# A change to a kernel

A Trainium2 kernel in raw Bass. Each change is traced through the code before it is run; then its result is given, and at the end why.

## The inputs

From the reference program:

~~~python
kernel_name = 'mk_adj_resnorm_d4_adj_64_50afb9'
~~~

The reference program's inputs, by name, type and shape:

~~~text
x: float32 [8, 2048, 64]
adj: int32 [8, 2048, 2048]
L0_gnn_W: float32 [64, 64]
L0_gnn_a: float32 [128]
L0_gnn_W_res: float32 [64, 64]
L0_gnn_gamma: float32 [64]
L0_gnn_beta: float32 [64]
L1_gnn_W1: float32 [64, 64]
L1_gnn_b1: float32 [64]
L1_gnn_a1: float32 [64]
L1_gnn_ba1: float32 [1]
L1_gnn_a2: float32 [64]
L1_gnn_ba2: float32 [1]
L2_gnn_Wv: float32 [4, 64, 64]
L2_gnn_bv: float32 [4, 64]
L2_gnn_Wq: float32 [4, 64, 64]
L2_gnn_bq: float32 [4, 64]
L2_gnn_Wk: float32 [4, 64, 64]
L2_gnn_bk: float32 [4, 64]
L3_gnn_beta: float32 [1]
L3_gnn_bias: float32 [1]
~~~

## The kernel

This version passes the check below. Parts that the changes do not touch are left out, as marked.

~~~python
from contextlib import ExitStack
import concourse.bass as bass
from concourse import mybir
F32 = mybir.dt.float32
BF16 = mybir.dt.bfloat16
I32 = mybir.dt.int32
ALU = mybir.AluOpType
ACT = mybir.ActivationFunctionType
AX = mybir.AxisListType.X
P = 128
BANK = 512
NO_EDGE = 9.0e15
LOWEST = -3.0e38
GAT_SLOPE = 0.2
COL_SLOPE = 0.01
EPS = 1e-5
HEADS = 4
def build(nc, x, adj, w0, w0_t, a0, gamma, beta, w1, w1_t, b1, a1, ba1, a2, ba2,
          wv, bv, wq, bq, wk, bk, cos_beta, cos_bias, out):
    B, N, D = x.shape
    T = N // P
    GROUP = BANK // P
    G = T // GROUP
    HALF = N // 2
    C = HEADS * D
    assert D * 2 == P and T == GROUP * G and N == 4 * BANK
    ctx = ExitStack()
    with ctx:
        def sb(name, shape, dt=F32):
            return ctx.enter_context(nc.sbuf_tensor(name, shape, dt))
# ... lines 31 to 37 stand in the diff
        q_hh = sb("q_hh", [P, N], BF16)
        q_mm = sb("q_mm", [P, N], BF16)
        q_hl = sb("q_hl", [P, N], BF16)
        k_hm = sb("k_hm", [P, N], BF16)
        k_lh = sb("k_lh", [P, N], BF16)
        values = sb("values", [P, T, C])
# ... lines 44 to 55 stand in the diff
        norms = sb("norms", [P, T])
        ident = sb("ident", [P, P])
        ident_b = sb("ident_b", [P, P], BF16)
        fold = sb("fold", [P, D])
        ones = sb("ones", [P, P])
        plus_half = sb("plus_half", [P, T])
        w0_sb = sb("w0_sb", [P, 2 * D + 2])
# ... lines 63 to 74 left out
        line_bias = sb("line_bias", [P, 4])
        b1_row = sb("b1_row", [P, D])
        bv_row = sb("bv_row", [P, C])
        gamma_row = sb("gamma_row", [P, D])
        beta_row = sb("beta_row", [P, D])
        bq_col = sb("bq_col", [P, HEADS])
        bk_col = sb("bk_col", [P, HEADS])
# ... lines 82 to 90 stand in the diff
        norm_row = probs[:, 1, :]
        v_norm = folded_in[:, 0:GROUP * D].rearrange("p (s d) -> p s d", s=GROUP)
        recips = relus[:, :, :].rearrange("p a b -> p (a b)").rearrange("p (s n) -> p s n", s=2)
        tmp_a = relus[:, 0, :].rearrange("p (t d) -> p t d", t=T)
        tmp_b = relus[:, 1, :].rearrange("p (t d) -> p t d", t=T)
# ... lines 96 to 102 stand in the diff
        r_shift = sem("r_shift")
        r_probs = sem("r_probs")
        r_turned = sem("r_turned")
        r_evac_dve = sem("r_evac_dve")
        r_evac_act = sem("r_evac_act")
        r_product = sem("r_product")
        r_prod_out = sem("r_prod_out")
        r_folded = sem("r_folded")
# ... lines 111 to 117 stand in the diff
        loads = [
            (w0_sb[0:D, 0:2 * D], w0), (w1_sb[0:D, 0:D], w1), (wv_sb[0:D, :], wv),
            (wq_sb[0:D, :, 0:D], wq), (wq_sb[0:D, :, D:P], wq),
            (wk_sb[0:D, :, 0:D], wk), (wk_sb[0:D, :, D:P], wk),
            (w0t_sb[:, :], w0_t), (w1t_sb[:, :], w1_t),
            (a_cols[:, 0:2], a0), (a_cols[:, 2:3], a1), (a_cols[:, 3:4], a2), (b1_col[:, :], b1.rearrange("a d -> d a")),
            (ba_cols[:, 0:1], ba1.to_broadcast([P, 1])), (ba_cols[:, 1:2], ba2.to_broadcast([P, 1])),
            (b1_row[:, :], b1.to_broadcast([P, D])), (bv_row[:, :], bv.to_broadcast([P, C])),
            (gamma_row[:, :], gamma.to_broadcast([P, D])), (beta_row[:, :], beta.to_broadcast([P, D])),
            (bq_col[0:D, :], bq), (bq_col[D:P, :], bq), (bk_col[0:D, :], bk), (bk_col[D:P, :], bk),
            (cos_cols[:, 0:1], cos_beta.to_broadcast([P, 1])), (cos_cols[:, 1:2], cos_bias.to_broadcast([P, 1])),
        ]
        with nc.Block() as block:
            @block.sync
            def _(sp):
                sp.wait_ge(zeroed, 7)
                for dst, src in loads:
                    sp.dma_start(dst, src).then_inc(landed, 16)
            @block.gpsimd
# ... lines 137 to 145 stand in the diff
                                   pattern=[[-1, P]], channel_multiplier=1).then_inc(made, 1)
            @block.vector
            def _(dve):
                dve.wait_ge(made, 1)
                dve.tensor_copy(ident_b[:], ident[:]).then_inc(made, 1)
                dve.tensor_tensor(fold[:], ident[:, 0:D], ident[:, D:P], ALU.add).then_inc(made, 1)
                dve.wait_ge(landed, 16 * len(loads))
                dve.tensor_copy(b1_wide[:], b1_col[:].to_broadcast([D, P])).then_inc(made, 1)
                dve.tensor_scalar(bq_col[:], bq_col[:], float(D) ** -0.5, None, ALU.mult).then_inc(made, 1)
            @block.tensor
            def _(pe):
                pe.wait_ge(made, 5)
                pe.wait_ge(landed, 16 * len(loads))
                for c, wt in enumerate((w0t_sb, w1t_sb)):
                    pe.matmul(ps[0:D, 2 * c:2 * c + 2], wt[:], a_cols[:, 2 * c:2 * c + 2],
                              start=True, stop=True).then_inc(made, 1)
                for c in range(2):
                    pe.matmul(ps[:, BANK + c:BANK + c + 1], b1_wide[:], a_cols[:, 2 + c:3 + c],
                              start=True, stop=True).then_inc(made, 1)
            @block.scalar
            def _(act):
                act.preload_act_table_set("natural_log_exp_and_others")
                act.wait_ge(made, 9)
                act.activation(w0_sb[0:D, 2 * D:2 * D + 2], ps[0:D, 0:2], ACT.Copy)
                act.activation(w1_sb[0:D, D:D + 2], ps[0:D, 2:4], ACT.Copy)
                for c in range(2):
                    act.activation(line_bias[:, 2 + c:3 + c], ps[:, BANK + c:BANK + c + 1], ACT.Identity,
                                   bias=ba_cols[:, c:c + 1])
        bounds = {}
        def wait_apart(eng, semaphore, value):
            if eng.engine not in bounds:
                bounds[eng.engine] = eng.alloc_register(f"bound_{len(bounds)}")
            bound = bounds[eng.engine]
            eng.reg_mov(bound, value)
            eng.wait_ge(made, 1)
            eng.wait_ge(semaphore, bound)
# ... lines 182 to 184 left out
        def load(b):
            with nc.Block() as block:
                @block.sync
                def _(sp):
                    sp.dma_start(nodes[:], x[b].rearrange("(t p) d -> p t d", p=P)).then_inc(x_landed, 16)
                    rows = adj.rearrange("b (t p) j -> b t p j", p=P)
                    def group(g, first):
                        for s in range(GROUP):
                            if not first:
                                sp.wait_ge(adj_used, b * T + g * GROUP + (s + 1 - GROUP))
                            sp.dma_start(adj_in[:, s, :], rows[b, g * GROUP + s]).then_inc(adj_landed[s], 16)
                    group(0, True)
                    with sp.Fori(1, G) as g:
                        group(g, False)
                @block.vector
                def _(dve):
                    with dve.Fori(0, G) as g:
                        for s in range(GROUP):
                            dve.wait_ge(adj_landed[s], b * (16 * G) + g * 16 + 16)
                            dve.tensor_scalar(mask[:, g * GROUP + s, :], adj_in[:, s, :], 1.0, NO_EDGE,
                                              ALU.subtract, ALU.mult).then_inc(adj_used, 1)
                    wait_apart(dve, x_landed, b * 16 + 16)
# ... lines 207 to 209 left out
        def transpose_nodes(turn):
            with nc.Block() as block:
                @block.gpsimd
                def _(pool):
                    pool.tensor_scalar(twice[:, :, D:P], nodes[:], 1.0, 0.0, ALU.mult, ALU.add).then_inc(doubled, 1)
                @block.vector
                def _(dve):
                    dve.tensor_copy(twice[:, :, 0:D], nodes[:]).then_inc(doubled, 1)
                    for q in (1, 3):
                        dve.wait_ge(xt_ready, turn * 4 + q + 1)
                        dve.tensor_copy(feat_t[:, q * BANK:(q + 1) * BANK], ps[:, q * BANK:(q + 1) * BANK])
                @block.tensor
                def _(pe):
                    pe.wait_ge(doubled, turn * 2 + 2)
                    for t in range(T):
                        mm = pe.transpose(ps[:, t * P:(t + 1) * P], twice[:, t, :], ident[:])
                        if t % 4 == 3:
                            mm.then_inc(xt_ready, 1)
                @block.scalar
                def _(act):
                    for q in (0, 2):
                        act.wait_ge(xt_ready, turn * 4 + q + 1)
                        act.activation(feat_t[:, q * BANK:(q + 1) * BANK], ps[:, q * BANK:(q + 1) * BANK], ACT.Copy)
# ... lines 233 to 236 left out
        def node_operands(turn, layer):
            weights, stride, at = ((w0_sb, 2 * P, 2 * D), (w1_sb, P, D))[layer]
            with nc.Block() as block:
                @block.gpsimd
                def _(pool):
                    zero = line_cols[:, :, :, :].rearrange("p r t c -> p (r t c)").bitcast(F32)
                    pool.memset(zero, 0.0).then_inc(cols_zeroed, 1)
                    wait_apart(pool, cols_zeroed, turn * 3 + 1)
                    pool.memset(line_cols[:, 0, :, 3:6], 1.0).then_inc(cols_zeroed, 1)
                    pool.memset(line_cols[:, 1, :, 0:3], 1.0).then_inc(cols_zeroed, 1)
                @block.tensor
                def _(pe):
                    for t in range(T):
                        mm = pe.matmul(ps[:, t * stride:t * stride + at + 2], feat_t[:, t * P:(t + 1) * P],
                                       weights[:, 0:at + 2], start=True, stop=True)
                    mm.then_inc(v_ready, 1)
                    pe.wait_ge(cols_zeroed, turn * 3 + 3)
                    pe.wait_ge(line_step, turn * 8 + 8)
                    for r in range(2):
                        for t in range(T):
                            mm = pe.transpose(ps[:, r * HALF:(r + 1) * HALF].bitcast(BF16)[:, t * P:(t + 1) * P],
                                              line_cols[:, r, t, :], ident_b[:])
                        mm.then_inc(cols_turned, 1)
                @block.vector
                def _(dve):
                    products = ps[:, 0:T * stride].rearrange("p (t c) -> p t c", t=T)
                    dve.wait_ge(v_ready, turn + 1)
                    for r in range(2):
                        dve.tensor_scalar(line[:, r, :], products[:, :, at + r], line_bias[:, 2 * layer + r:2 * layer + r + 1],
                                          None, ALU.add).then_inc(line_step, 1)
                    if layer == 0:
                        dve.tensor_copy(mixed[:], products[:, :, D:2 * D]).then_inc(line_step, 1)
                        dve.tensor_copy(v_head[:], products[:, :, 0:D])
                    else:
                        dve.tensor_tensor(v_head[:], products[:, :, 0:D], b1_row[:].unsqueeze(1).to_broadcast([P, T, D]),
                                          ALU.add).then_inc(line_step, 1)
                    dve.wait_ge(line_step, turn * 8 + 3)
                    dve.wait_ge(cols_zeroed, turn * 3 + 3)
# ... lines 275 to 277 left out
                    for n in range(2):
                        dve.tensor_copy(line_hi[:], line[:]).then_inc(line_step, 1)
                        dve.wait_ge(line_step, turn * 8 + (4 + 2 * n))
                        parts(n)
                        dve.tensor_tensor(line[:], line[:], line_hi[:], ALU.subtract).then_inc(line_step, 1)
                        dve.wait_ge(line_step, turn * 8 + (5 + 2 * n))
                    dve.tensor_copy(line_cols[:, 0, :, 2], line[:, 0, :])
                    dve.tensor_copy(line_cols[:, 1, :, 5], line[:, 1, :]).then_inc(line_step, 1)
                    wait_apart(dve, cols_turned, turn * 2 + 2)
                    dve.tensor_copy(k_hm[:], ps[:, HALF:N].bitcast(BF16))
                @block.scalar
                def _(act):
                    act.wait_ge(cols_turned, turn * 2 + 1)
                    act.activation(q_hh[:], ps[:, 0:HALF].bitcast(BF16), ACT.Copy)
        values_ready = sem("values_ready")
        def head_values(b):
            with nc.Block() as block:
                @block.tensor
                def _(pe):
                    for t in range(T):
                        mm = pe.matmul(ps[:, t * C:(t + 1) * C], feat_t[:, t * P:(t + 1) * P], wv_sb[:],
                                       start=True, stop=True)
                        if t % 4 == 3:
                            mm.then_inc(values_ready, 1)
                @block.vector
                def _(dve):
                    dve.memset(mixed[:], 0.0)
                    for q in range(4):
                        dve.wait_ge(values_ready, b * 4 + (q + 1))
                        dve.tensor_tensor(values[:, 4 * q:4 * q + 4, :],
                                          ps[:, q * 4 * C:(q + 1) * 4 * C].rearrange("p (t c) -> p t c", t=4),
                                          bv_row[:].unsqueeze(1).to_broadcast([P, 4, C]), ALU.add)
# ... lines 310 to 313 left out
        def split_q_k(dve, base, copied_base, q, k):
            lo, up = slice(0, D), slice(D, P)
# ... lines 316 to 334 left out
        def head_operands(b, h):
            turn = b * HEADS + h
            with nc.Block() as block:
                @block.scalar
                def _(act):
                    act.activation(wq_h[:], wq_sb[:, h, :], ACT.Copy).then_inc(picked, 1)
                    act.activation(wk_h[:], wk_sb[:, h, :], ACT.Copy).then_inc(picked, 1)
                    act.activation(v_head[:], values[:, :, bass.ds(h * D, D)], ACT.Copy)
                    wait_apart(act, qk_ready, turn * 2 + 1)
                    act.activation(lines[:, 0, :], ps[:, 0:N], ACT.Identity, bias=bq_col[:, bass.ds(h, 1)],
                                   scale=float(D) ** -0.5).then_inc(qk_copied, 1)
                    wait_apart(act, qk_ready, turn * 2 + 2)
                    act.activation(lines[:, 1, :], ps[:, N:2 * N], ACT.Identity,
                                   bias=bk_col[:, bass.ds(h, 1)]).then_inc(qk_copied, 1)
                @block.tensor
                def _(pe):
                    for r, w in enumerate((wq_h, wk_h)):
                        pe.wait_ge(picked, turn * 2 + r + 1)
                        for q in range(4):
                            c = r * N + q * BANK
                            mm = pe.matmul(ps[:, c:c + BANK], w[:], feat_t[:, q * BANK:(q + 1) * BANK],
                                           start=True, stop=True)
                        mm.then_inc(qk_ready, 1)
                @block.vector
                def _(dve):
# ... lines 360 to 367 stand in the diff
                    body(g, False, False)
                body(G - 1, False, True)
            with nc.Block() as block:
                @block.tensor
                def _(pe):
                    def scores(g, k, hf, free):
                        if not free:
                            pe.wait_ge(r_scaled, n0 * 2 + g * (2 * GROUP) + (2 * k + hf - 1))
                        tile = g * GROUP + k
                        for q in range(2):
                            col = hf * HALF + q * BANK
                            dst = ps[:, S0 + col:S0 + col + BANK]
                            for n, (a, c) in enumerate(passes):
                                pe.matmul(dst, a[:, bass.ds(tile * P, P)], c[:, col:col + BANK],
                                          start=(n == 0), stop=False)
# ... lines 383 to 522 stand in the diff
        c_recip = sem("c_recip")
        c_cos = sem("c_cos")
        c_scaled = sem("c_scaled")
        c_shift = sem("c_shift")
        c_probs = sem("c_probs")
        c_inv = sem("c_inv")
        c_values = sem("c_values")
# ... lines 530 to 532 left out
        def attention_columns(b, cosine):
            turn = b * 2 + (1 if cosine else 0)
            n0 = turn * T
            UNITS = 4 if cosine else 2
            WIDTH = N // UNITS
            u0 = b * (6 * T) + (2 * T if cosine else 0)
            def groups(eng, body):
                body(0, True, False)
                with eng.Fori(1, G - 1) as g:
                    body(g, False, False)
                body(G - 1, False, True)
            with nc.Block() as block:
                @block.tensor
                def _(pe):
                    def edges(dst, tile, i0, first_in_bank):
                        for u in range(4):
                            mm = pe.matmul(dst[:, u * P:(u + 1) * P], mask[:, i0 + u, bass.ds(tile * P, P)],
                                           ident_b[:], start=(first_in_bank and u == 0),
                                           stop=(u == 3), skip_group_check=True)
                        return mm
                    def scores(g, k, unit, first):
                        tile = g * GROUP + k
                        n = UNITS * k + unit
                        if not (first and n < 2):
                            pe.wait_ge(c_scaled, u0 + g * (UNITS * GROUP) + (n - 1))
                        if cosine:
                            dst = ps[:, S0 + (unit % 2) * BANK:S0 + (unit % 2 + 1) * BANK]
                            for i, (a, c) in enumerate(((q_hh, k_hm), (q_mm, k_hm), (q_hl, k_lh))):
                                pe.matmul(dst, a[:, bass.ds(tile * P, P)], c[:, unit * BANK:(unit + 1) * BANK],
                                          start=(i == 0), stop=(i == 2))
                            at = S0 + HALF + (unit % 2) * BANK
                            mm = edges(ps[:, at:at + BANK], tile, unit * 4, True)
                        else:
                            for q in range(2):
                                col = unit * HALF + q * BANK
                                dst = ps[:, S0 + col:S0 + col + BANK]
                                pe.matmul(dst, q_hh[:, bass.ds(tile * P, P)], k_hm[:, col:col + BANK],
                                          start=True, stop=False, skip_group_check=True)
                                mm = edges(dst, tile, col // P, False)
                        mm.then_inc(c_scores, 1)
                    def product(g, k, banks, first, last):
                        if banks[0] == 0:
                            pe.wait_ge(c_values, n0 + g * GROUP + (k + 1))
                        for bank in banks:
                            for up in range(2):
                                q = 2 * bank + up
                                mm = pe.matmul(ps[up * D:(up + 1) * D, C0 + bank * BANK:C0 + (bank + 1) * BANK],
                                               v_norm[:, k, :], probs_t[:, k, q * BANK:(q + 1) * BANK],
                                               start=first, stop=last)
                        if banks[-1] == 1:
                            mm.then_inc(c_product, 1)
                    def body(g, first, last):
                        for k in range(GROUP):
                            for bank in range(2):
                                for unit in range(bank * UNITS // 2, (bank + 1) * UNITS // 2):
                                    scores(g, k, unit, first)
                                if k >= 2:
                                    product(g, k - 2, (bank,), first and k == 2, False)
                                elif not first:
                                    product(g - 1, k + 2, (bank,), False, False)
# ... lines 593 to 595 left out
                    for c in range(2 * GROUP):
                        if c % GROUP == 0:
                            pe.wait_ge(c_prod_out, turn * 2 + c // GROUP + 1)
                        mm = pe.transpose(ps[:, c * P:(c + 1) * P], halves[:, c * P:(c + 1) * P], ident[:])
                    mm.then_inc(c_folded, 1)
                @block.scalar
                def _(act):
                    def relu(g, k):
                        for hf in range(2):
                            act.wait_ge(c_scores, u0 + g * (2 * GROUP) + (2 * k + hf + 1))
                            act.activation(relus[:, 2 * (k % 2) + hf, :], ps[:, S0 + hf * HALF:S0 + (hf + 1) * HALF],
                                           ACT.Relu, scale=1.0 / COL_SLOPE - 1.0).then_inc(c_relu, 1)
                    def recip(g, k, free):
                        dst = recips[:, k % 2, :]
                        if not free:
                            wait_apart(act, c_cos, b * (4 * T) + g * (4 * GROUP) + (4 * k - 4))
                        act.activation(dst, norm_row, ACT.Ln, bias=cos_cols[:, 1:2],
                                       scale=norms[:, bass.ds(g * GROUP + k, 1)]).then_inc(c_ln, 1)
                        act.wait_ge(c_ln, b * T + g * GROUP + (k + 1))
                        act.activation(dst, dst, ACT.Exp, scale=-1.0).then_inc(c_recip, 1)
                    def exp(g, k):
                        wait_apart(act, c_shift, n0 + g * GROUP + (k + 1))
                        act.activation(probs_t[:, k, :], probs_t[:, k, :], ACT.Exp,
                                       bias=shift[:, k % 2:k % 2 + 1],
                                       accum_out=denom[:, bass.ds(g * GROUP + k, 1)]).then_inc(c_probs, 1)
                    def body(g, first, last):
# ... lines 622 to 634 left out
                    act.wait_ge(c_product, n0 + T)
                    act.activation(halves[:, 0:BANK], ps[:, C0:C0 + BANK], ACT.Copy).then_inc(c_prod_out, 1)
                    act.activation(halves[:, BANK:2 * BANK], ps[:, C0 + BANK:C0 + 2 * BANK], ACT.Copy).then_inc(c_prod_out, 1)
                @block.vector
                def _(dve):
                    def normalize(g, k):
                        tile = g * GROUP + k
                        dve.wait_ge(c_probs, n0 + g * GROUP + (k + 1))
                        dve.reciprocal(inv[:, bass.ds(tile, 1)], denom[:, bass.ds(tile, 1)]).then_inc(c_inv, 1)
                        dve.wait_ge(c_inv, n0 + g * GROUP + (k + 1))
                        dve.tensor_scalar(v_norm[:, k, :], v_head[:, tile, :], inv[:, bass.ds(tile, 1)], None,
                                          ALU.mult).then_inc(c_values, 1)
                    def body(g, first, last):
                        for k in range(GROUP):
                            if not first:
                                dve.wait_ge(c_product, n0 + g * GROUP + (k - 3))
                            for unit in range(UNITS):
                                n = UNITS * k + unit
                                dst = probs_t[:, k, unit * WIDTH:(unit + 1) * WIDTH]
                                top = rowmax[:, k % 2, unit:unit + 1]
                                if cosine:
                                    bank = S0 + (unit % 2) * BANK
# ... lines 657 to 659 left out
                                    dve.scalar_tensor_tensor(dst, ps[:, bank:bank + BANK], cos_cols[:, 0:1],
                                                             recips[:, k % 2, unit * BANK:(unit + 1) * BANK],
                                                             ALU.mult, ALU.mult).then_inc(c_cos, 1)
                                    wait_apart(dve, c_cos, b * (4 * T) + g * (4 * GROUP) + (n + 1))
                                    dve.tensor_tensor_reduce(dst, ps[:, bank + HALF:bank + HALF + BANK], dst, 1.0, LOWEST,
                                                             ALU.add, ALU.max, top).then_inc(c_scaled, 1)
# ... lines 666 to 671 left out
                            dve.tensor_reduce(shift[:, k % 2:k % 2 + 1], rowmax[:, k % 2, 0:UNITS], AX, ALU.max,
                                              negate=True).then_inc(c_shift, 1)
# ... lines 674 to 733 left out
        def finish_layer(b, layer):
# ... lines 735 to 761 left out
            with nc.Block() as block:
                @block.vector
                def _(dve):
                    steps(dve, None)
                @block.scalar
                def _(act):
                    steps(None, act)
                if layer == 3:
                    @block.sync
                    def _(sp):
                        sp.wait_ge(done, base + STEPS[3])
                        sp.dma_start(out[b].rearrange("(t p) d -> p t d", p=P), nodes[:]).then_inc(stored, 16)
                        wait_apart(sp, stored, b * 16 + 16)
        n_step = sem("n_step")
        diag_made = sem("diag_made")
        def cosine_operands(b):
            with nc.Block() as block:
                @block.scalar
                def _(act):
                    act.activation(lines[:, 0, :], feat_t[:], ACT.Copy).then_inc(qk_copied, 1)
                    act.activation(lines[:, 1, :], feat_t[:], ACT.Copy).then_inc(qk_copied, 1)
                    act.activation(tmp_a, nodes[:], ACT.Square).then_inc(n_step, 1)
                    act.activation(v_head[:], nodes[:], ACT.Copy)
                @block.vector
                def _(dve):
# ... lines 787 to 799 left out
                def _(pool):
                    pool.wait_ge(n_step, b * 3 + 2)
                    pool.tensor_tensor(norms[:], stat_a[:], plus_half[:], ALU.pow).then_inc(n_step, 1)
                @block.tensor
                def _(pe):
                    for q in range(4):
                        if q == 0:
                            pe.wait_ge(diag_made, b * (T + 4) + T)
                        pe.matmul(ps[:, q * BANK:(q + 1) * BANK], ones[:], diag[:, q * BANK:(q + 1) * BANK],
                                  start=True, stop=True).then_inc(diag_made, 1)
# ... lines 810 to 861 left out
~~~

## The check

Each version is built for the chip and then run in the instruction-level simulator with its race detector on. The run must end, and the outputs must be finite and agree with the reference within bounds. A version can fail by a data race, a semaphore race, a deadlock, NaN or inf, wrong values, a read of memory that it has not written, or a refusal by the build. The simulator fills memory that was never written with NaN and refuses most reads of bytes that still belong to an earlier tile. The race detector takes semaphore waits and drains, with what follows from them, as order. Queue order serves between TensorE's matmuls and transposes, except in the row-tile case below; on another engine it does not order a compute instruction's write after an earlier compute instruction's read, whatever the distance. It also counts as data races, when nothing orders them, two engines on one PSUM bank and 32-partition quadrant, reads included; two matmuls from different row tiles of one tiling mode into one bank and quadrant; and two Pool instructions in which different Q7 cores both read or both write the same 16 partitions, the cores being counted from each operand's start partition. A wait on an engine's compute instruction covers its earlier compute instructions. Most reads of SBUF or PSUM bytes last written under another tensor's name are refused, padding included.

## Change 1, to the kernel above

~~~diff
--- before.py
+++ after.py
@@ -31,7 +31,7 @@
         def sem(name):
             return ctx.enter_context(nc.semaphore(name))
         mask = sb("mask", [P, T, N], BF16)
-        turned = sb("turned", [P, T, BANK])
+        turned = sb("turned", [P, 2, T, 2 * P])
         probs = sb("probs", [P, 2, N])
         relus = sb("relus", [P, 4, HALF])
         feat_t = sb("feat_t", [P, N])
@@ -44,12 +44,12 @@
         v_head = sb("v_head", [P, T, D])
         nodes = sb("nodes", [P, T, D])
         mixed = sb("mixed", [P, T, D])
-        part = sb("part", [P, GROUP, D])
+        part = sb("part", [P, 2, 2, D])
         denom = sb("denom", [P, T])
         inv = sb("inv", [P, T])
         rowmax = sb("rowmax", [P, 2, 4])
         shift = sb("shift", [P, 2])
-        folded_in = sb("folded_in", [P, BANK])
+        folded_in = sb("folded_in", [P, 2 * P])
         stat_a = sb("stat_a", [P, T])
         stat_b = sb("stat_b", [P, T])
         root = sb("root", [P, T])
@@ -82,9 +82,9 @@
         cos_cols = sb("cos_cols", [P, 2])
         line = sb("line", [P, 2, T])
         line_hi = sb("line_hi", [P, 2, T], BF16)
-        adj_in = turned[:, :, :].rearrange("p a b -> p (a b)").rearrange(
+        adj_in = turned[:, :, :, :].rearrange("p s a b -> p (s a b)").rearrange(
             "p (s n) -> p s n", s=GROUP).bitcast(I32)
-        probs_t = turned[:, :, :].rearrange("p a b -> p (a b)").rearrange("p (s n) -> p s n", s=GROUP)
+        probs_t = turned[:, :, :, :].rearrange("p s a b -> p (s a b)").rearrange("p (s n) -> p s n", s=GROUP)
         lines = probs
         twice = probs[:, 0, :].rearrange("p (t e) -> p t e", t=T)
         halves = probs[:, 0, :]
@@ -96,7 +96,7 @@
         diag = relus[:, 2:4, :].rearrange("p a b -> p (a b)")
         line_cols = probs[:, 1, :].bitcast(BF16).rearrange("p (r t c) -> p r t c", r=2, t=T)
         ps = ctx.enter_context(nc.psum_tensor("ps", [P, 8 * BANK], F32))
-        S0, T0, O0, C0 = 0, N, N + 3 * BANK, N
+        S0, T0, O0, F0, C0 = 0, N, N + 2 * BANK, N + 3 * BANK, N
         r_scores = sem("r_scores")
         r_relu = sem("r_relu")
         r_scaled = sem("r_scaled")
@@ -111,7 +111,6 @@
         r_inv = sem("r_inv")
         r_mixed = sem("r_mixed")
         r_lrn = sem("r_lrn")
-        start_at_one = (r_evac_act, r_evac_dve, r_product, r_folded, r_mixed)
         landed = sem("landed")
         zeroed = sem("zeroed")
         made = sem("made")
@@ -137,9 +136,7 @@
             def _(pool):
                 for t in (w0_sb, w1_sb, wv_sb, wq_sb, wk_sb, ident, line_bias):
                     pool.memset(t[:], 0.0).then_inc(zeroed, 1)
-                for n, freed in enumerate(start_at_one):
-                    part = slice(n * P // len(start_at_one), (n + 1) * P // len(start_at_one))
-                    pool.memset(ones[:, part], 1.0).then_inc(freed, 1)
+                pool.memset(ones[:], 1.0)
                 pool.memset(plus_half[:], 0.5)
                 pool.wait_ge(zeroed, 7)
                 pool.affine_select(out=ident[:], in_=ident[:], compare_op=ALU.not_equal, fill=1.0, base=0,
@@ -360,8 +357,7 @@
                     split_q_k(dve, (turn + b) * 8, (turn + b) * 2, lines[:, 0, :], lines[:, 1, :])
         def attention_rows(turn, passes, weight):
             n0 = turn * T
-            g0 = turn * G
-            BANKS = (0, 1, 2, 0)
+            p0 = turn * (T // 2)
             def groups(eng, body):
                 body(0, True, False)
                 with eng.Fori(1, G - 1) as g:
@@ -383,140 +379,167 @@
                             mm = pe.matmul(dst, ident_b[:], mask[:, tile, col:col + BANK],
                                            start=False, stop=True)
                         mm.then_inc(r_scores, 1)
-                    def transposes(g, k, chunks):
+                    def transposes(g, k, chunks, first):
                         for c in chunks:
                             if c == 0:
                                 pe.wait_ge(r_probs, n0 + g * GROUP + (k + 1))
-                            if c == 0 or c == 3:
-                                pe.wait_ge(r_evac_dve, n0 * 2 + g * (2 * GROUP) + (2 * k + 1 + (c == 3)))
-                            else:
-                                pe.wait_ge(r_evac_act, n0 * 2 + g * (2 * GROUP) + (2 * k + 1))
-                            bank = T0 + BANKS[c] * BANK
+                            if not (first and k == 0 and c < 2):
+                                pe.wait_ge((r_evac_dve, r_evac_act)[c % 2], n0 * 2 + g * (2 * GROUP) + (2 * k + c // 2))
+                            bank = T0 + (c % 2) * BANK
                             for u in range(4):
                                 j = 4 * c + u
                                 mm = pe.transpose(ps[:, bank + u * P:bank + (u + 1) * P],
                                                   probs[:, k % 2, j * P:(j + 1) * P], ident[:])
                             mm.then_inc(r_turned, 1)
-                    def product(g):
-                        pe.wait_ge(r_evac_act, n0 * 2 + g * (2 * GROUP) + (2 * GROUP + 1))
-                        pe.wait_ge(r_evac_dve, n0 * 2 + g * (2 * GROUP) + (2 * GROUP + 1))
-                        pe.wait_ge(r_mixed, g0 + g + 1)
-                        for j in range(T):
-                            half = (j % 2) * D
-                            mm = pe.matmul(ps[half:half + D, O0:O0 + BANK], v_head[:, j, :], turned[:, j, :],
-                                           start=(j < 2), stop=(j >= T - 2))
-                        mm.then_inc(r_product, 1)
-                    def turn_product(g):
-                        pe.wait_ge(r_prod_out, g0 + g + 1)
-                        for k in range(GROUP):
-                            mm = pe.transpose(ps[:, O0 + k * P:O0 + (k + 1) * P], folded_in[:, k * P:(k + 1) * P],
+                    def product(g, s, quarters, first):
+                        for c in quarters:
+                            if c == 0:
+                                pe.wait_ge(r_evac_act, n0 * 2 + g * (2 * GROUP) + 4 * (s + 1))
+                                pe.wait_ge(r_evac_dve, n0 * 2 + g * (2 * GROUP) + 4 * (s + 1))
+                                if not (first and s == 0):
+                                    pe.wait_ge(r_prod_out, p0 + g * 2 + s)
+                            for j in range(4 * c, 4 * c + 4):
+                                half = (j % 2) * D
+                                mm = pe.matmul(ps[half:half + D, O0:O0 + 2 * P], v_head[:, j, :], turned[:, s, j, :],
+                                               start=(j < 2), stop=(j >= T - 2))
+                        if quarters[-1] == 3:
+                            mm.then_inc(r_product, 1)
+                    def turn_product(g, s, first):
+                        pe.wait_ge(r_prod_out, p0 + g * 2 + (s + 1))
+                        if not (first and s == 0):
+                            pe.wait_ge(r_mixed, p0 + g * 2 + s)
+                        for k in range(2):
+                            mm = pe.transpose(ps[:, F0 + k * P:F0 + (k + 1) * P], folded_in[:, k * P:(k + 1) * P],
                                               ident[:])
                         mm.then_inc(r_folded, 1)
-                    def body(g, first, last):
+                    def body(g, first, last, second=False):
                         for k in range(GROUP):
                             more = not (last and k >= GROUP - 2)
-                            if k == 0 and not first:
-                                product(g - 1)
-                            transposes(g, k, (0, 1, 2))
+                            pair = (g, 0) if k >= 2 else (g - 1, 1)
+                            busy = k >= 2 or not first
+                            transposes(g, k, (0, 1), first)
                             if more:
                                 scores(g, k + 2, 0, False)
-                            transposes(g, k, (3,))
+                            if k % 2 == 0 and not first:
+                                turn_product(g - 1, k // 2, second)
+                            if busy:
+                                product(*pair, (2 * (k % 2),), first)
+                            transposes(g, k, (2, 3), first)
                             if more:
                                 scores(g, k + 2, 1, False)
-                            if k == 0 and not first:
-                                turn_product(g - 1)
+                            if busy:
+                                product(*pair, (2 * (k % 2) + 1,), first)
                     for k in range(2):
                         for hf in range(2):
                             scores(0, k, hf, k == 0)
-                    groups(pe, body)
-                    product(G - 1)
-                    turn_product(G - 1)
+                    body(0, True, False)
+                    body(1, False, False, True)
+                    with pe.Fori(2, G - 1) as g:
+                        body(g, False, False)
+                    body(G - 1, False, True)
+                    turn_product(G - 1, 0, False)
+                    product(G - 1, 1, (0, 1, 2, 3), False)
+                    turn_product(G - 1, 1, False)
                 @block.scalar
                 def _(act):
-                    def evacuate(g, k):
-                        for c in (1, 2):
-                            act.wait_ge(r_turned, n0 * 4 + g * (4 * GROUP) + (4 * k + c + 1))
-                            if k == 0:
-                                act.wait_ge(r_product, g0 + g + 1)
-                            bank = T0 + BANKS[c] * BANK
-                            act.activation(turned[:, 4 * c:4 * c + 4, k * P:(k + 1) * P],
-                                           ps[:, bank:bank + BANK].rearrange("p (a b) -> p a b", a=4),
-                                           ACT.Copy).then_inc(r_evac_act, 1)
-                    def copy_product(g):
-                        act.wait_ge(r_product, g0 + g + 2)
-                        act.wait_ge(r_folded, g0 + g + 1)
-                        act.activation(folded_in[:], ps[:, O0:O0 + BANK], ACT.Copy).then_inc(r_prod_out, 1)
-                    def relu(g, k):
-                        for hf in range(2):
-                            act.wait_ge(r_scores, n0 * 2 + g * (2 * GROUP) + (2 * k + hf + 1))
-                            act.activation(relus[:, hf, :], ps[:, S0 + hf * HALF:S0 + (hf + 1) * HALF],
-                                           ACT.Relu, scale=1.0 / GAT_SLOPE - 1.0).then_inc(r_relu, 1)
+                    def evacuate(g, k, c, first):
+                        act.wait_ge(r_turned, n0 * 4 + g * (4 * GROUP) + (4 * k + c + 1))
+                        if k % 2 == 0 and c == 1 and not first:
+                            act.wait_ge(r_product, p0 + g * 2 + (k // 2 - 1))
+                        act.activation(turned[:, k // 2, 4 * c:4 * c + 4, (k % 2) * P:(k % 2 + 1) * P],
+                                       ps[:, T0 + BANK:T0 + 2 * BANK].rearrange("p (a b) -> p a b", a=4),
+                                       ACT.Copy).then_inc(r_evac_act, 1)
+                    def copy_product(g, s, first):
+                        act.wait_ge(r_product, p0 + g * 2 + (s + 1))
+                        if not (first and s == 0):
+                            act.wait_ge(r_folded, p0 + g * 2 + s)
+                        act.activation(folded_in[:], ps[:, O0:O0 + 2 * P], ACT.Copy).then_inc(r_prod_out, 1)
+                    def relu(g, k, hf):
+                        act.wait_ge(r_scores, n0 * 2 + g * (2 * GROUP) + (2 * k + hf + 1))
+                        act.activation(relus[:, hf, :], ps[:, S0 + hf * HALF:S0 + (hf + 1) * HALF],
+                                       ACT.Relu, scale=1.0 / GAT_SLOPE - 1.0).then_inc(r_relu, 1)
                     def exp(g, k):
                         wait_apart(act, r_shift, n0 + g * GROUP + (k + 1))
                         act.activation(probs[:, k % 2, :], probs[:, k % 2, :], ACT.Exp,
                                        bias=shift[:, k % 2:k % 2 + 1],
                                        accum_out=denom[:, bass.ds(g * GROUP + k, 1)]).then_inc(r_probs, 1)
+                    def body(g, first, last, second=False):
+                        for k in range(GROUP):
+                            more = not (last and k >= GROUP - 2)
+                            evacuate(g, k, 1, first)
+                            if k % 2 == 0 and not first:
+                                copy_product(g - 1, k // 2, second)
+                            if not (last and k == GROUP - 1):
+                                exp(g, k + 1)
+                            if more:
+                                relu(g, k + 2, 0)
+                            evacuate(g, k, 3, first)
+                            if more:
+                                relu(g, k + 2, 1)
+                    relu(0, 0, 0)
+                    relu(0, 0, 1)
+                    exp(0, 0)
+                    relu(0, 1, 0)
+                    relu(0, 1, 1)
+                    body(0, True, False)
+                    body(1, False, False, True)
+                    with act.Fori(2, G - 1) as g:
+                        body(g, False, False)
+                    body(G - 1, False, True)
+                    copy_product(G - 1, 0, False)
+                    copy_product(G - 1, 1, False)
+                @block.vector
+                def _(dve):
+                    def leaky(g, k, hf, free):
+                        if hf == 0 and not free:
+                            dve.wait_ge(r_turned, n0 * 4 + g * (4 * GROUP) + (4 * k - 4))
+                        wait_apart(dve, r_relu, n0 * 2 + g * (2 * GROUP) + (2 * k + hf + 1))
+                        dve.tensor_tensor_reduce(
+                            probs[:, k % 2, hf * HALF:(hf + 1) * HALF], ps[:, S0 + hf * HALF:S0 + (hf + 1) * HALF],
+                            relus[:, hf, :], GAT_SLOPE, LOWEST, ALU.add, ALU.max,
+                            rowmax[:, k % 2, hf:hf + 1]).then_inc(r_scaled, 1)
+                        if hf == 1:
+                            dve.wait_ge(r_scaled, n0 * 2 + g * (2 * GROUP) + (2 * k + 2))
+                            dve.tensor_reduce(shift[:, k % 2:k % 2 + 1], rowmax[:, k % 2, 0:2], AX, ALU.max,
+                                              negate=True).then_inc(r_shift, 1)
+                    def evacuate(g, k, c, first):
+                        dve.wait_ge(r_turned, n0 * 4 + g * (4 * GROUP) + (4 * k + c + 1))
+                        if k % 2 == 0 and c == 0 and not first:
+                            dve.wait_ge(r_product, p0 + g * 2 + (k // 2 - 1))
+                        dve.tensor_copy(turned[:, k // 2, 4 * c:4 * c + 4, (k % 2) * P:(k % 2 + 1) * P],
+                                        ps[:, T0:T0 + BANK].rearrange("p (a b) -> p a b", a=4)).then_inc(r_evac_dve, 1)
+                    def mix(g, s):
+                        tile = g * GROUP + 2 * s
+                        pair = p0 * 2 + g * 4 + 2 * s
+                        dve.wait_ge(r_probs, n0 + g * GROUP + 2 * (s + 1))
+                        zs = inv[:, bass.ds(tile, 2)]
+                        dve.reciprocal(zs, denom[:, bass.ds(tile, 2)]).then_inc(r_inv, 1)
+                        dve.wait_ge(r_folded, p0 + g * 2 + (s + 1))
+                        prod = ps[:, F0:F0 + 2 * P].rearrange("p (k h d) -> p k d h", k=2, h=2)
+                        dve.tensor_reduce(part[:, s], prod, AX, ALU.add).then_inc(r_mixed, 1)
+                        dve.wait_ge(r_inv, pair + 1)
+                        dve.wait_ge(r_mixed, p0 + g * 2 + (s + 1))
+                        dve.tensor_tensor(part[:, s], part[:, s], zs.unsqueeze(2).to_broadcast([P, 2, D]),
+                                          ALU.mult).then_inc(r_inv, 1)
+                        dst = mixed[:, bass.ds(tile, 2), :]
+                        dve.wait_ge(r_inv, pair + 2)
+                        dve.scalar_tensor_tensor(dst, part[:, s], weight, dst, ALU.mult, ALU.add)
                     def body(g, first, last):
                         for k in range(GROUP):
-                            evacuate(g, k)
-                            if k == 0 and not first:
-                                copy_product(g - 1)
-                            if not (last and k == GROUP - 1):
-                                exp(g, k + 1)
-                            if not (last and k >= GROUP - 2):
-                                relu(g, k + 2)
-                    relu(0, 0)
-                    exp(0, 0)
-                    relu(0, 1)
-                    groups(act, body)
-                    copy_product(G - 1)
-                @block.vector
-                def _(dve):
-                    def leaky(g, k, free):
-                        if not free:
-                            dve.wait_ge(r_turned, n0 * 4 + g * (4 * GROUP) + (4 * k - 4))
+                            more = not (last and k >= GROUP - 2)
+                            evacuate(g, k, 0, first)
+                            if k % 2 == 0 and not first:
+                                mix(g - 1, k // 2)
+                            evacuate(g, k, 2, first)
+                            if more:
+                                leaky(g, k + 2, 0, False)
+                                leaky(g, k + 2, 1, False)
+                    for k in range(2):
                         for hf in range(2):
-                            wait_apart(dve, r_relu, n0 * 2 + g * (2 * GROUP) + (2 * k + hf + 1))
-                            dve.tensor_tensor_reduce(
-                                probs[:, k % 2, hf * HALF:(hf + 1) * HALF], ps[:, S0 + hf * HALF:S0 + (hf + 1) * HALF],
-                                relus[:, hf, :], GAT_SLOPE, LOWEST, ALU.add, ALU.max,
-                                rowmax[:, k % 2, hf:hf + 1]).then_inc(r_scaled, 1)
-                        dve.wait_ge(r_scaled, n0 * 2 + g * (2 * GROUP) + (2 * k + 2))
-                        dve.tensor_reduce(shift[:, k % 2:k % 2 + 1], rowmax[:, k % 2, 0:2], AX, ALU.max,
-                                          negate=True).then_inc(r_shift, 1)
-                    def evacuate(g, k):
-                        for c in (0, 3):
-                            dve.wait_ge(r_turned, n0 * 4 + g * (4 * GROUP) + (4 * k + c + 1))
-                            if k == 0 and c == 0:
-                                dve.wait_ge(r_product, g0 + g + 1)
-                            bank = T0 + BANKS[c] * BANK
-                            dve.tensor_copy(turned[:, 4 * c:4 * c + 4, k * P:(k + 1) * P],
-                                            ps[:, bank:bank + BANK].rearrange("p (a b) -> p a b", a=4)).then_inc(r_evac_dve, 1)
-                    def mix(g):
-                        dve.wait_ge(r_probs, n0 + g * GROUP + GROUP)
-                        zs = inv[:, bass.ds(g * GROUP, GROUP)]
-                        dve.reciprocal(zs, denom[:, bass.ds(g * GROUP, GROUP)]).then_inc(r_inv, 1)
-                        dve.wait_ge(r_folded, g0 + g + 2)
-                        prod = ps[:, O0:O0 + BANK].rearrange("p (k h d) -> p k d h", k=GROUP, h=2)
-                        dve.tensor_reduce(part[:], prod, AX, ALU.add).then_inc(r_mixed, 1)
-                        dve.wait_ge(r_inv, g0 * 2 + g * 2 + 1)
-                        dve.wait_ge(r_mixed, g0 + g + 2)
-                        dve.tensor_tensor(part[:], part[:], zs.unsqueeze(2).to_broadcast([P, GROUP, D]),
-                                          ALU.mult).then_inc(r_inv, 1)
-                        dst = mixed[:, bass.ds(g * GROUP, GROUP), :]
-                        dve.wait_ge(r_inv, g0 * 2 + g * 2 + 2)
-                        dve.scalar_tensor_tensor(dst, part[:], weight, dst, ALU.mult, ALU.add)
-                    def body(g, first, last):
-                        for k in range(GROUP):
-                            evacuate(g, k)
-                            if not (last and k >= GROUP - 2):
-                                leaky(g, k + 2, False)
-                            if k == 1 and not first:
-                                mix(g - 1)
-                    leaky(0, 0, True)
-                    leaky(0, 1, True)
+                            leaky(0, k, hf, True)
                     groups(dve, body)
-                    mix(G - 1)
+                    mix(G - 1, 0)
+                    mix(G - 1, 1)
         c_scores = sem("c_scores")
         c_relu = sem("c_relu")
         c_ln = sem("c_ln")
~~~

### Trace

1. The hunks in order.
- `turned` becomes [P,2,T,256], still 8192 fp32 per partition. `part` becomes [P,2,2,D], and `folded_in` shrinks to 256 columns.
- `adj_in` and `probs_t` flatten the 4-D `turned`.
- PSUM: T0 takes banks 4 and 5, O0 moves to bank 6, and F0 is new at bank 7.
- `start_at_one` and its Pool increments go. `ones` is filled by one memset without an increment.
- `p0 = turn*8` replaces `g0`, and `BANKS` goes.
- PE: product runs per pair of tiles, in quarters. `turn_product` uses F0, and group 1 is peeled.
- ACT: evacuates chunks 1 and 3 and copies the product, with relu split by half.
- DVE: evacuates chunks 0 and 2, and `mix` runs per pair.

Constants: T=16, GROUP=4, G=4, N=2048, HALF=1024, D=64.

2. Views. 2·16·256 = 8192 = 4·2048, so `probs_t` and `adj_in` keep [P,4,2048] over contiguous bytes. `v_norm` needs `folded_in[:, 0:256]`, exactly the new width. `part` stays at 256 elements. Space does not grow. Left-out lines that might index `turned` are not printed.

3. Removed increments. Five semaphores now start at 0, so every wait on them must have lost its +1. `ones` is written before `affine_select`, whose `made` increment covers earlier Pool work. PE first waits `made` >= 5 in the same setup block and reads `ones` only later, in `cosine_operands`. Settled by `pe.wait_ge(made, 5)`.

4. PE transposes against evacuation. Each tile gives 4 `r_turned`, 2 `r_evac_dve` (c=0,2) and 2 `r_evac_act` (c=1,3). The wait is `n0*2 + g*8 + 2k + c//2`.
- g=0,k=0: c=0,1 skip it, while c=2 and c=3 wait for 1, the evacuation of c=0 or c=1.
- g=1,k=0,c=0: waits for 8, all of group 0.
- g=3,k=3,c=3: waits for 24+6+1=31, the evacuation of (3,3,1).

Bank 4 belongs to PE and DVE, bank 5 to PE and ACT. Evacuators wait `4*k + c + 1`, the matching `r_turned`. No PSUM collision follows here.

5. Is `turned` overwritten while product reads it? Product (g,s) has ordinal 2g+s+1. Evacuation at k=0 writes slot 0, last read by (g-1,0), ordinal 2g-1, and waits `p0 + g*2 + (0-1)`. At k=2, slot 1 was read by (g-1,1), ordinal 2g, and the wait is `p0 + g*2 + 0`. Each engine waits at its first chunk (`c == 1` for ACT, `c == 0` for DVE), ahead of its other chunk and the odd tile. With g=0 nothing in this block precedes. The slots are protected.

6. Does product see complete data? Product (g,s) needs tiles 2s and 2s+1 of the group, and the count through tile 2s+1 is 2(2s+2)=4(s+1) evacuations on each engine, exactly both waits. They stand at c==0, before every quarter. For (0,0) the wait is 4, for (3,1) it is 24+8=32. Quarters run in order: (g,0) takes 0,1 at k=2 and 2,3 at k=3; (g,1) takes 0,1 at k=0 and 2,3 at k=1 of the next group. `r_product` rises only after quarter 3.

7. Do start flags clobber partial sums? j=0 starts partitions 0-63 and j=1 starts 64-127, in bank 6. The Trainium skill's PSUM page says first_mm clears the bank only over the quadrants written, so the halves are independent. Interleaved scores and transposes go to banks 0-5, `turn_product` to bank 7. Both halves use K=128, so they are column tiles of one row tile. The sums survive.

8. Bank 6 and `folded_in`. Product (g,s) waits `r_prod_out` >= p0+2g+s, the copy of its predecessor; only (0,0) skips. `copy_product` waits its own ordinal on `r_product`, and `r_folded` >= p0+2g+s, the previous transpose having read `folded_in`. For group 1, `second` skips only for (0,0). At the end, copy (3,1) waits product 8 and fold 7. Both directions are ordered.

9. Bank 7. `turn_product(g,s)` waits its copy (2g+s+1) and, except (0,0), `r_mixed` >= p0+2g+s. `mix` waits `r_folded` >= p0+2g+s+1 before its reduce. For (3,1) that is copy 8, mixed 7, then folded 8. PE writing against DVE reading is closed by `r_mixed`, which sits on the reduce itself.

10. `mix` on DVE. `r_inv` rises by 2 per pair, 16 per turn: pair = 2·p0+4g+2s. The waits pair+1 and pair+2 cover the reciprocal and the multiply; `r_mixed` covers the reduce. `prod` is [P,2,64,2] and reduces to [P,2,64], matching `part[:, s]`; `zs` broadcasts to the same shape. `denom` is read after `r_probs` for tile 2s+1. Shapes and reads after writes hold, and the reduce has just one PSUM input.

11. Does the next write to `part[:, s]` race with the last `scalar_tensor_tensor`, which has no increment? Take s=1: mix(2,1) runs at k=2 of g=3. DVE then evacuates (3,2,2), incrementing `r_evac_dve`. PE product(3,1) waits for 32, and mix(3,1) waits the fold that follows it. For s=0, mix(2,0) at k=0 of g=3 precedes evacuation (3,0,2), and product (3,0) waits for count 28. Thus a wait covers the earlier read before `part` is rewritten. In the tail, mix(3,0) and mix(3,1) use different slots. The chain orders it.

12. Scores, `relus`, `probs`. Scores (k,hf) waits `2k+hf-1`, leaky (k-1,hf), which itself followed relu. Relu(k+2,hf) waits those scores, so `relus[hf]` is free. Leaky(k+2,0) waits `r_turned` 4(k+2)-4 = 4k+4, all chunks of tile k; this also implies exp(k), so `shift` and `rowmax` are free. The `hf == 0` restriction loses nothing, because half 1 follows on the same engine. Prelude leaky calls use both untouched slots.

13. Deadlock, middle trip g=2,k=0. PE: transposes c=0,1; scores(2,0) needs leaky(1,0), done in the previous trip; `turn_product(1,0)` needs ACT copy(1,0).
ACT: evacuation c=1, whose product wait was met at k=3 of g=1; copy(1,0) needs fold 2 of this turn, `turn_product(0,1)`, issued at k=2 of g=1. Then exp(1), and relu(2,0) whose scores were issued before the fold.
DVE: evacuation c=0, then mix(1,0) needs that fold, issued before c=2,3. PE's `r_mixed` >= p0+2 is mix(0,1), at k=2 of g=1. PE product(1,1) needs copy(1,0), already made. Chunks 2,3 then need only this tile's first evacuations, and ACT c=3 precedes relu(2,1). The cycle does not form.

14. Trip k=2, g=2. PE `turn_product(1,1)` needs copy(1,1), made by ACT after evacuation c=1; that evacuation's product(1,1) ended at k=1. It needs `r_mixed` p0+3, mix(1,0) from k=0. Product(2,0) needs copy(1,1) too. No cycle.

15. Tail. PE: fold(3,0) needs copy(3,0), made after ACT's last body since product(3,0) ended at k=3; its `r_mixed` p0+6 is mix(2,1), at k=2. Product(3,1) needs copy 7 of the turn, already made. Fold(3,1) needs mix(3,0), which waits fold(3,0) and `r_probs` for tile (3,1). First trip: product(0,0) at k=2 waits four evacuations, made in k=0,1. The totals per turn (8 products, copies, folds, mixes; 32 evacuations per engine) match p0 and n0*2, so the next turn starts aligned.

16. Semaphore races: each changed semaphore now has one incrementing engine. Pool's former shared increment is gone, and no clear appears. Values never ask for more than the producer has scheduled.

17. Weighing. No fault was found in the printed lines. The riskiest new access is the evacuation into a `turned` slot while the pair product is spread over two tiles; it closes at `r_product, p0 + g * 2 + (k // 2 - 1)`. The residual risk is in left-out lines that may use the altered names. The forecast is that the version passes.

Verdict before the run: it passes the check (chance of passing: 88 in 100).

### Result

The version passed the check.

## Why change 1 passed

A near version failed with a data race:

~~~text
RaceCondition: Single-core race (core 0)
WRITE(part) without proper synchronization with prior op READ(part) which is DVE instruction #178, but this WRITE is only synchronized with DVE instructions through #177.
Prior Instruction I-2227 : DVE TensorScalarPtr wait:S[r_inv]>=R[DVE_tmp_2224] out=[dt.float32@mixed_set+768:[[1024, 128], [1, 128]]] in=[dt.float32@part_set:[[128, 128], [1, 128]], 1, dt.float32@mixed_set+768:[[1024, 128], [1, 128]]] op0=AluOpType.mult reverse0=False op1=AluOpType.add reverse1=False apply_transpose=False is_tensor_scalar_addr=False is_scalar_tensor_tensor=True is_tensor_tensor_scan=False negate_second_output=False 
[cut]
~~~

From that version to this one:

~~~diff
--- before.py
+++ after.py
@@ -45,5 +45,5 @@
         nodes = sb("nodes", [P, T, D])
         mixed = sb("mixed", [P, T, D])
-        part = sb("part", [P, 2, D])
+        part = sb("part", [P, 2, 2, D])
         denom = sb("denom", [P, T])
         inv = sb("inv", [P, T])
@@ -517,12 +517,12 @@
                         dve.wait_ge(r_folded, p0 + g * 2 + (s + 1))
                         prod = ps[:, F0:F0 + 2 * P].rearrange("p (k h d) -> p k d h", k=2, h=2)
-                        dve.tensor_reduce(part[:], prod, AX, ALU.add).then_inc(r_mixed, 1)
+                        dve.tensor_reduce(part[:, s], prod, AX, ALU.add).then_inc(r_mixed, 1)
                         dve.wait_ge(r_inv, pair + 1)
                         dve.wait_ge(r_mixed, p0 + g * 2 + (s + 1))
-                        dve.tensor_tensor(part[:], part[:], zs.unsqueeze(2).to_broadcast([P, 2, D]),
+                        dve.tensor_tensor(part[:, s], part[:, s], zs.unsqueeze(2).to_broadcast([P, 2, D]),
                                           ALU.mult).then_inc(r_inv, 1)
                         dst = mixed[:, bass.ds(tile, 2), :]
                         dve.wait_ge(r_inv, pair + 2)
-                        dve.scalar_tensor_tensor(dst, part[:], weight, dst, ALU.mult, ALU.add)
+                        dve.scalar_tensor_tensor(dst, part[:, s], weight, dst, ALU.mult, ALU.add)
                     def body(g, first, last):
                         for k in range(GROUP):
~~~

The place where it could most easily have broken is the drain: `mix(G - 1, 0)` and `mix(G - 1, 1)` run back to back on VectorE. The last read of `part`, `dve.scalar_tensor_tensor(dst, part[:, s], weight, dst, ALU.mult, ALU.add)`, has no increment. The newest point the second call can rely on is the multiply covered by `dve.wait_ge(r_inv, pair + 2)`.

In the near version both calls used one buffer, so the second `tensor_reduce(part[:], ...)` overwrote what the first was still allowed to read. The message fits: the unordered read is #178 and order reaches only #177. Its `mixed_set+768` is 12·64, tile 12, which is `mix(3, 0)`. The writer is not printed; it is very likely the reduce of `mix(3, 1)`.

`part = sb("part", [P, 2, 2, D])` with `part[:, s]` puts the pair in different slots. The previous reader of slot 1, `mix(2, 1)`, precedes evacuation (3,2,2). `product(3, 1)` waits for that at `4 * (s + 1)`, count 32, and the order passes through `r_product`, `r_prod_out` and `r_folded` to the reduce. Slot 0 closes likewise at count 28.

The deciding rule comes from the check: queue order off TensorE does not order a compute instruction's write after an earlier compute instruction's read.

On a chip. No chip run of this version is shown, and a pass in the simulator leaves that open.

The trace in hindsight. The forecast was right. Step 11 decided it: it asked about the unincremented `scalar_tensor_tensor`, followed evacuation counts 28 and 32, and noted that "In the tail, mix(3,0) and mix(3,1) use different slots", which is exactly what the near version lacked. Step 17 named the `turned` slots as riskiest, although the near run failed on `part`; both places had been closed. The pass settles for the simulator the open doubt about left-out lines using the altered names (steps 2 and 17), and agrees with the deadlock tracing of steps 13 to 15.

To carry over. When work on a VectorE scratch buffer is split into smaller calls, check the drain, where two calls become adjacent: the last read needs a covering wait or an explicit drain before the next write, or the calls need separate slots.
